# Transformer layer: causal attention and top-2 expert feed-forward, four sequences

A Trainium2 kernel in raw Bass, and a series of changes to it. Each change is traced through the code, then its result is given.

A Python list, `SCHED`, holds every part of the layer, and each engine's program walks that one list and runs its own share of each part. Sixteen attention units (four heads of one batch each) go through twelve score steps; 36 maxima per unit are taken ahead of time, and their negations are placed in every fourth row of `qT` by the `rows` parts. Routing runs beside unit 1, token rows are scattered to `xs` in DRAM, and eleven groups of expert blocks run in units 4 to 14. PSUM results rotate over three `aux` banks and two `sc` pairs, apart from the value sums and the setup transpose of `small` in `ov`. Semaphore targets such as `D_AFTER`, `AUXI` and `PAIRI` are computed from `SCHED`, so they follow the parts when the list changes.

## The inputs

The reference program's inputs, by name, type and shape:

~~~text
L0_attn_x: float32 [4, 1024, 128]
L0_attn_w_qkv: float32 [128, 384]
L0_attn_w_proj: float32 [128, 128]
L0_attn_b_proj: float32 [128]
L0_ffn_Wg: float32 [8, 128]
L0_ffn_W1: float32 [8, 128, 512]
L0_ffn_b1: float32 [8, 512]
L0_ffn_W2: float32 [8, 512, 128]
L0_ffn_b2: float32 [8, 128]
~~~

## The kernel

This version passes the check below. Parts that the changes do not touch are left out, as marked.

~~~python
from contextlib import ExitStack
import concourse.bass as bass
import numpy as np
from concourse import mybir
F32 = mybir.dt.float32
F32R = mybir.dt.float32r
BF16 = mybir.dt.bfloat16
I32 = mybir.dt.int32
ACT = mybir.ActivationFunctionType
ALU = mybir.AluOpType
AX = mybir.AxisListType
B, T, C = 4, 1024, 128
TOK = B * T
P = 128
NT = TOK // P
TPB = T // P
H, D = 16, 8
HG = 4
G4 = H // HG
UNITS = B * G4
E, I = 8, 512
CH = I // P
W = 512
EPS = 1e-5
SCALE = float(D) ** -0.5
LOW = -3.0e38
MASKED = -1.0e30
BK = 256
TOPK = 2
NBLK = (TOPK * TOK - E) // BK + E
GB = 4
FILL = 384
SLOTS = NBLK * BK
XW = C + 1
SPARE = 6
BACK = TOPK * TOK + SPARE * P
THR = TOK // BK
VD = D + 1
VPAD = 32
K_ID, K_MASK, K_U, K_ONE = 0, P, P + W, 2 * P + W
K_RANK = 3 * P + W
K_THR = K_RANK + E
K_LOWER = K_THR + THR
K_BLK = K_LOWER + E * E
K_DEST = K_BLK + NBLK
CONSTS = K_DEST + TOPK * NT + SPARE
SUB = [(0, j, P * j, W - P * j) for j in range(4)] + [(1, j, W, W) for j in range(4)] + \
      [(1, j, P * j, T - P * j) for j in range(4, TPB)]
NS = len(SUB)
DIAG = [s for s, (c, j, q, n) in enumerate(SUB) if q == P * j]
MAXES = [[(0, 0, P, 0), (2, 0, 3 * P, 0)], [(3, 0, W, 0)], [(1, 0, 2 * P, 0), (5, W, 2 * P, 0)]] + \
        [[(i, 0, W, 1)] for i in range(4, TPB)] + [[(4, W, P, 0), (6, W, 3 * P, 0)], [(7, W, W, 0)]]
NM = HG * len(MAXES)
HALF_M = HG * 3
EARLY_M = 18
FFN_UNIT = list(range(4, UNITS - 1))
GROUP_OF = {u: f for f, u in enumerate(FFN_UNIT)}
NGRP = len(FFN_UNIT)
FIRST = [NBLK * f // NGRP for f in range(NGRP + 1)]
VG_TILES = [[TPB * b + t for t in x] for b in range(B) for x in ((0, 1, 2), (3, 4, 5), (6, 7))]
NORM_TILES = [range(0, 4), range(4, 8)] + [range(TPB * b, TPB * b + TPB) for b in range(1, B)]
PIECES = 13
BESIDE_M = 3
ROUTE = 12
def blocks_of(f):
    return range(FIRST[f], FIRST[f + 1])
def uses(f, i):
    return sum(FIRST[g + 1] - FIRST[g] > i for g in range(f + 1))
def user_before(f, i):
    for g in range(f - 1, -1, -1):
        if FIRST[g + 1] - FIRST[g] > i:
            return g, FIRST[g] + i
    return None
def sent(lane, f):
    return len(range(lane, BK // P * FIRST[f], SPARE))
def half_of(f, i):
    return [b for b in blocks_of(f) if (b - FIRST[f]) // 2 == i]
def maxima():
    return [("max", n, m) for n in range(UNITS) for m in range(NM)]
def with_negations(group):
    return list(group) + [("negate", x[1], int(x[2] == NM - 1)) for x in group if x[2] in (HALF_M - 1, NM - 1)]
def setup_parts():
    parts = [("stats", 0), ("stats", 1), ("weights",), ("norm", 0), ("norm", 1), ("warm", -1, -3, 20)]
    parts += [("xt", 0), ("warm", -1, -2, 5), ("xt", 1), ("warm", -1, -1, 6)]
    parts += [("qk", 0, j, c) for c in range(2) for j in range(2)]
    parts += [("relay", 0)] + [("fetch", e) for e in range(E)] + [("relay", 1)]
    parts += [("vg", 0), ("stats", 2), ("norm", 2), ("vg", 1), ("vg", 2), ("stats", 3), ("norm", 3)]
    parts.append(("warm", -1, 0, 20))
    for i in range(0, EARLY_M, 2):
        parts += [("warm", -1, i + 1, 3)] + with_negations(maxima()[i:i + 2])
        if i + 2 == HALF_M:
            parts.append(("rows", 0, 0))
    return parts
BESIDE = {
    (0, 0): [("relay", 2), ("w1", 0), ("clear", 0), ("clear", 1)],
    (0, 1): [("xt", 2), ("w1", 1), ("clear", 2)],
    (0, 2): [("xt", 3), ("w1", 2), ("w1_out", 0), ("clear", 3)],
    (0, 3): [("vg", 3), ("w1", 3), ("w1_out", 1), ("clear", 4)],
    (0, 4): [("vg", 4), ("stats", 4), ("norm", 4), ("w1_out", 2), ("clear", 5)],
    (0, 5): [("vg", 5), ("xt", 4), ("w1_out", 3), ("clear", 6)],
    (0, 6): [("xt", 5), ("vg", 6), ("clear", 7)],
    (0, 7): [("vg", 7), ("w1", 4), ("clear", 8)],
    (0, 8): [("vg", 8), ("xt", 6), ("w1", 5), ("clear", 9)],
    (0, 9): [("xt", 7), ("vg", 9), ("w1", 6), ("w1_out", 4), ("clear", 10)],
    (0, 10): [("vg", 10), ("w1", 7), ("w1_out", 5), ("clear", 11)],
    (0, 11): [("vg", 11), ("w1_out", 6), ("clear", 12)],
    (1, 0): [("route", 0), ("w1_out", 7)],
    (1, 1): [("route", 1), ("route", 2)],
    (1, 2): [("route", 3)],
    (1, 3): [("route", 4), ("gate",), ("prefix",)],
    (1, 4): [("route", 5)],
    (1, 5): [("route", 6)],
    (1, 6): [("route", 7)],
    (1, 7): [("route", 8)],
    (1, 8): [("route", 9), ("route", 10)],
    (1, 9): [("route", 11)],
}
def row_phase(n, s, maxima):
    low, high = [x for x in maxima if x[2] % HG < 2], [x for x in maxima if x[2] % HG >= 2]
    first = [(low, 1), (high, 0)] if len(low) >= len(high) else [(high, 0), (low, 1)]
    parts = []
    for beside, half in first:
        parts += beside[:1] + [("scores", n, s, half)] + beside[1:]
    return parts
def counts(n):
    if n in GROUP_OF:
        rest = NM - BESIDE_M * len(blocks_of(GROUP_OF[n]))
        return [rest * (i + 1) // NS - rest * i // NS for i in range(NS)]
    first = {0: [6, 6, 6], 2: [6, 6, 6]}.get(n, [4, 4, 4])
    rest = {0: 24, 1: 18, UNITS - 1: 0}.get(n, 24)
    return first + [rest * (i + 1) // 9 - rest * i // 9 for i in range(9)]
def unit_parts(n, stream):
    parts, f, nf = [], GROUP_OF.get(n), GROUP_OF.get(n + 1)
    late_rows = []
    def take(count):
        group = with_negations([next(stream) for _ in range(count)])
        late_rows.extend(("rows",) + x[1:] for x in group if x[0] == "negate")
        return group
    def late_values():
        if n > 0:
            parts.extend([("values", n - 1, NS - 1), ("evacuate", n - 1, 1)])
    if n >= 1 and n + 2 < UNITS:
        parts.append(("relay", n + 2))
    if f is not None:
        for b in blocks_of(f):
            parts.append(("hidden", f, b))
            if b - FIRST[f] == 1:
                late_values()
            parts.extend(take(BESIDE_M))
        if f + 1 < NGRP:
            parts.append(("load_up", f + 1))
    subs = [(b, u) for b in blocks_of(f) for u in range(BK // P)] if f is not None else []
    step_of = (2, 3, 4, 5, 7, 8) if len(subs) == 6 else range(2, 2 + len(subs))
    for s in range(NS):
        due, late_rows[:] = list(late_rows), []
        group = take(counts(n)[s])
        parts.append(("step", n, s))
        only = [x for x in group if x[0] == "max"]
        parts.extend(row_phase(n, s, only[:4]))
        parts.extend(x for x in group if x not in only[:4])
        if s == 0 and f is None:
            late_values()
        if s > 0:
            parts.append(("values", n, s - 1))
        parts.extend(due)
        parts.extend(BESIDE.get((n, s), []))
        if s == 1 and n > 0:
            parts.append(("turn", n - 1, 1))
        if subs and s - 1 in step_of:
            parts.append(("send", f) + subs[step_of.index(s - 1)])
        if subs and s in step_of:
            parts.append(("down", f) + subs[step_of.index(s)])
        if s == 4:
            parts.append(("evacuate", n, 0))
        if s == 3 and n % G4 == 0 and n > 0:
            parts.append(("columns", n // G4 - 1, 1))
        if s == 6:
            parts.append(("turn", n, 0))
        if s in (5, 7) and (n == 6 or (n % G4 == 0 and n > G4)):
            parts.append(("project", 0 if n == 6 else n // G4 - 1, s // 2 - 2))
        if s in (2, 3, 4, 5) and n % G4 == 1 and n // G4 + 1 < B:
            parts.append(("qk", n // G4 + 1, s % 2, s // 2 - 1))
        if s == 8 and n % G4 == G4 - 1:
            parts.append(("columns", n // G4, 0))
        if s == 11 and n == UNITS - 1:
            parts.append(("project", B - 1, 0))
        if s == 9 and f is not None and f + 1 < NGRP:
            parts.append(("load_down", f + 1))
        if nf is not None and s == 8:
            parts.append(("load_rows", nf))
            if nf == 0:
                parts.extend([("reload",), ("load_up", 0), ("load_down", 0)])
        if nf is not None and s in (10, 11):
            parts.append(("rows_in", nf, s - 10))
        step = NS * n + s - (NS + 10)
        if 0 <= step < 22:
            parts.extend([("scatter", 0, 0)] * (TOPK * NT * (step + 1) // 22 - TOPK * NT * step // 22))
        if n == UNITS - 1 and s == 0:
            parts.extend(("fetch_back", b) for b in range(B))
        if n == UNITS - 1 and s in (2, 4, 6, 8):
            b = (2, 4, 6, 8).index(s)
            parts.append(("combine", b))
            if b < B - 1:
                parts.append(("store", b, 0))
    parts.extend(late_rows)
    return parts
def aim(n, s):
    if (n, s) == (0, 0):
        return 0
    return 2900 if n in GROUP_OF else 3300 if n == UNITS - 1 else 4000
def array_use(part):
    what = part[0]
    if what == "scores":
        return SUB[part[2]][3] // 2
    if what == "values":
        return 4 * SUB[part[2]][3]
    if what == "max":
        return W // 4
    return {"turn": 1024, "xt": 1024, "columns": 1024, "rows_in": 1024, "project": 2048, "down": 2048, "rows": 256,
            "qk": 3 * W, "vg": 9 * (C + E), "hidden": 12 * BK}.get(what, 0)
def fill(parts):
    out = []
    for i, x in enumerate(parts):
        if x[0] != "step":
            out.append(x)
            continue
        end = next((j for j in range(i + 1, len(parts)) if parts[j][0] == "step" or parts[j][0] == "hidden"), len(parts))
        n, s = x[1:]
        short = aim(n, s) - sum(array_use(y) for y in parts[i:end])
        if short > 0:
            out.append(("warm", n, s, -(-short // FILL)))
    return out
def schedule():
    parts, stream = setup_parts(), iter(maxima()[EARLY_M:])
    for n in range(UNITS):
        parts += unit_parts(n, stream)
    n = UNITS - 1
    parts += [("store", B - 1, 0), ("values", n, NS - 1), ("warm", n, NS, 4), ("evacuate", n, 1), ("turn", n, 1),
              ("warm", n, NS + 1, 4), ("columns", B - 1, 1), ("warm", n, NS + 2, 3), ("project", B - 1, 1),
              ("store", B - 1, 1)]
    parts = fill(parts)
    scatters = iter([(t, k) for k in range(TOPK) for t in range(NT)])
    return [("scatter",) + next(scatters) if x[0] == "scatter" else x for x in parts]
SCHED = schedule()
FREES = {"xt": "D", "qk": "D", "vg": "A", "max": "D", "prefix": "D", "rows": "A", "turn": "D", "columns": "A",
         "project": "D", "rows_in": "D", "down": "D"}
AUX = [x for x in SCHED if x[0] in FREES]
AUXI = {x: i for i, x in enumerate(AUX)}
NEXT_AUX = {x: next((y for y in SCHED[i:] if y[0] in FREES), None) for i, x in enumerate(SCHED) if x[0] == "warm"}
D_AFTER = {x: sum(FREES[y[0]] == "D" for y in AUX[:i + 1]) for i, x in enumerate(AUX)}
A_AFTER = {x: sum(FREES[y[0]] == "A" for y in AUX[:i + 1]) for i, x in enumerate(AUX)}
PAIRS = [x for x in SCHED if x[0] in ("scores", "hidden")]
PAIRI = {x: i for i, x in enumerate(PAIRS)}
HIGH = {x: i for i, x in enumerate(x for x in SCHED if x[0] in ("xt", "qk", "rows_in"))}
NORMS = {x: i for i, x in enumerate(x for x in SCHED if x[0] == "norm")}
STATS = {x: i for i, x in enumerate(x for x in SCHED if x[0] == "stats")}
XT = {x: i for i, x in enumerate(x for x in SCHED if x[0] == "xt")}
VALS = {x: i for i, x in enumerate(x for x in SCHED if x[0] == "values")}
EVAC = {x: i for i, x in enumerate(x for x in SCHED if x[0] == "evacuate")}
SELS = {x: i for i, x in enumerate(x for x in SCHED if x[0] == "scores" and x[2] in DIAG)}
TURNS = {x: i for i, x in enumerate(x for x in SCHED if x[0] == "turn")}
PROJ = {x: i for i, x in enumerate(x for x in SCHED if x[0] == "project")}
ROWS = {x: i for i, x in enumerate(x for x in SCHED if x[0] == "rows")}
RELAYS = [x for x in SCHED if x[0] == "relay"]
LAST_MAX = {(n, c): max(D_AFTER["max", n, m] for m in (range(HALF_M) if c == 0 else range(HALF_M, NM)))
            for n in range(UNITS) for c in range(2)}
PACED = {x: [y for y in SCHED[:i] if y[0] == "scores"][-1] for i, x in enumerate(SCHED)
         if x[0] == "scatter" and any(y[0] == "scores" for y in SCHED[:i])}
def both(table, n, s):
    return max(table["scores", n, s, half] for half in range(2)) + 1
def relays(n):
    return 16 * (6 + 7 * (n // 3))
def wait(eng, sem, value):
    if value > 0:
        eng.wait_ge(sem, value)
def bcast(ap, n):
    return ap.unsqueeze(len(ap.shape)).to_broadcast([*ap.shape, n])
def mid(ap, n):
    return ap.unsqueeze(1).to_broadcast([ap.shape[0], n, ap.shape[1]])
def layer_kernel(nc, x, w_qkv, w_proj, b_proj, Wg, W1, b1, W2, b2, consts, out):
    ctx = ExitStack()
    with ctx:
        def sb(name, shape, dt=F32):
            return ctx.enter_context(nc.sbuf_tensor(name, shape, dt))
        def sem(name):
            return ctx.enter_context(nc.semaphore(name))
# ... lines 287 to 291 left out
        blk_no = cst[0:1, K_BLK:K_BLK + NBLK]
        dest = [cst[:, K_DEST + NT * k:K_DEST + NT * k + NT] for k in range(TOPK)]
        spare = cst[:, K_DEST + TOPK * NT:K_DEST + TOPK * NT + SPARE]
        wall = sb("wall", [P, 3 * C + E])
        wh, wl = sb("wh", [P, 3 * C + E], F32R), sb("wl", [P, 3 * C + E], F32R)
        wp, bp = sb("wp", [P, C]), sb("bp", [P, C])
        smallT = sb("smallT", [P, 72])
        b1T, wgT = smallT[:, 0:32], smallT[:, 64:72]
        xrow = sb("xrow", [P, NT, XW])
        xn = xrow[:, :, 0:C]
        xh, xl = sb("xh", [P, TOK], F32R), sb("xl", [P, TOK], F32R)
# ... lines 303 to 306 left out
        zero = cmask[:, 0:C]
        v = sb("v", [P, NT * H * VD + VPAD])
        probs = sb("probs", [P, 2, HG, W])
        maxes, mrow = sb("maxes", [P, TPB, 2, HG]), sb("mrow", [P, 4, HG])
# ... lines 311 to 321 left out
        ysb = sb("ysb", [P, 2 * GB, C])
        r12 = sb("r12", [P, TOPK, NT])
        posi, eb = sb("posi", [P, TOPK, NT], I32), sb("eb", [1, NBLK], I32)
        w1_in = hid[:, :, :, :].rearrange("p a b c -> p (a b c)").rearrange("p (e i) -> p e i", i=I)
        zrow = ysb[:, :, :].rearrange("p a c -> p (a c)")[:, 0:SPARE * XW].rearrange("p (v c) -> p v c", c=XW)
# ... lines 327 to 331 left out
        def gtile(i):
            return tmp[:, i * NT * E:(i + 1) * NT * E].rearrange("p (t e) -> p t e", e=E)
        norms = tmp[:, 6 * NT * E:]
        stats, meanvar = (norms[:, a * NT:(a + k) * NT].rearrange("p (t s) -> p t s", s=k) for a, k in ((0, 6), (6, 2)))
        rstd, veps = norms[:, 8 * NT:9 * NT], norms[:, 9 * NT:10 * NT]
        logits, eq, first1, rest, first2, slotv = (gtile(i) for i in range(6))
        scan = [attnT[:, 416 * i:416 * i + 416].rearrange("p (t e) -> p t e", e=E) for i in range(2)]
        tmp2 = xsin[:, :, :].rearrange("p t c -> p (t c)")
# ... lines 340 to 346 left out
        sc = [ctx.enter_context(nc.psum_tensor(f"sc{i}", [P, 2, W], F32)) for i in range(2)]
        aux = [ctx.enter_context(nc.psum_tensor(f"aux{i}", [P, W], F32)) for i in range(3)]
        ov = ctx.enter_context(nc.psum_tensor("ov", [P, W], F32))
        w1_scr = nc.dram_tensor("w1_scr", [E, P, 2 * I], F32, kind="Internal").ap()
        b_scr = nc.dram_tensor("b_scr", [E, P, CH + C], F32, kind="Internal").ap()
        xs = nc.dram_tensor("xs", [SLOTS, XW], F32, kind="Internal").ap()
        ys = nc.dram_tensor("ys", [BACK, C], F32, kind="Internal").ap()
# ... lines 354 to 363 left out
        cnt_ready, dlt_ready, ex_ready, slots_ready = sem("cnt_ready"), sem("dlt_ready"), sem("ex_ready"), sem("slots_ready")
        scattered, reloaded, based, gathered = sem("scattered"), [sem(f"reloaded{b}") for b in range(B)], sem("based"), [sem(f"gathered{b}") for b in range(B)]
        relayed = [sem(f"relayed{i}") for i in range(3)]
        aux_ready, aux_d, aux_a, high_done = sem("aux_ready"), sem("aux_d"), sem("aux_a"), sem("high_done")
# ... lines 368 to 376 left out
        def bank(part):
            return aux[AUXI[part] % 3]
        def pair(part):
            return sc[PAIRI[part] % 2]
        @block.sync
        def _(sp):
# ... lines 383 to 396 left out
            for part in SCHED:
                what = part[0]
                if what == "relay":
                    n = part[1]
                    i, rows = n % 3, slice(32 * (n % G4), 32 * (n % G4) + 32)
                    if n < 3:
                        sp.wait_ge(zeroed, 7)
                    else:
                        sp.wait_ge(sc_ready, both(PAIRI, n - 3, NS - 1))
                    if n % G4 == 0:
                        sp.wait_ge(aux_d, D_AFTER["qk", n // G4, 1, 1])
                    for r in range(3):
                        sp.dma_start(kT[i][r:P:4, :].bitcast(F32), (kqh, kql, kqh)[r][rows, 0, :].bitcast(F32)) \
                            .then_inc(relayed[i], 16)
                        if n == 0:
                            continue
                        sp.dma_start(qT[i][r:P:4, :].bitcast(F32), (kqh, kqh, kql)[r][rows, 1, :].bitcast(F32)) \
                            .then_inc(relayed[i], 16)
                    if n >= 3:
                        sp.dma_start(qT[i][3:P:4, :].bitcast(F32), mid(zero[0:32, :], T // P)).then_inc(relayed[i], 16)
                elif what == "fetch":
                    e = part[1]
                    sp.dma_start(w1_in[:, e, :], W1[e]).then_inc(w1_loaded, 16)
                elif what == "clear":
                    i = part[1]
                    sp.wait_ge(zrow_zero, 1)
                    sp.wait_ge(dest_set, 2)
                    sp.dma_start(xs.rearrange("(g v p) c -> g p v c", p=P, v=SPARE)[i], zrow).then_inc(xs_zero, 16)
                elif what == "rows":
                    n, c = part[1:]
                    sp.wait_ge(aux_a, A_AFTER[part])
                    sp.dma_start(qT[n % 3][3:P:4, W * c:W * c + W].bitcast(F32), mT[:, :].bitcast(F32)) \
                        .then_inc(rows_set[c], 16)
                elif what == "w1_out":
                    e = part[1]
                    sp.wait_ge(w1l_done, e + 1)
                    sp.dma_start(w1_scr[e], w1b[e % GB][:, :, :].bitcast(F32).rearrange("p a i -> p (a i)")) \
                        .then_inc(w1_stored, 16)
                elif what == "reload":
                    sp.wait_ge(scattered, 16 * TOPK * NT)
                    for b in range(B):
                        sp.dma_start(res[:, TPB * b:TPB * b + TPB, :], x_v[:, b]).then_inc(reloaded[b], 16)
                elif what == "load_rows":
                    f = part[1]
                    if f == 0:
                        sp.wait_ge(scattered, 16 * TOPK * NT)
                    else:
                        sp.wait_ge(aux_ready, AUXI["rows_in", f - 1, 1] + 1)
                        sp.wait_ge(back_ready, f)
                    sp.dma_start(xsin[:, 0:2 * len(blocks_of(f)), :],
                                 xs[BK * FIRST[f]:BK * FIRST[f + 1]].rearrange("(t p) c -> p t c", p=P)) \
                        .then_inc(rows_loaded, 16)
                elif what == "load_up":
                    f = part[1]
                    if f == 0:
                        sp.wait_ge(slots_ready, 1)
                        sp.wait_ge(w1_stored, 16 * E)
                    for i, b in enumerate(blocks_of(f)):
                        if user_before(f, i):
                            sp.wait_ge(sc_ready, PAIRI[("hidden",) + user_before(f, i)] + 1)
                        experts[b] = sp.value_load(eb[0:1, b:b + 1], min_val=0, max_val=E - 1)
                        sp.dma_start(w1b[i][:, :, :].bitcast(F32).rearrange("p a i -> p (a i)"),
                                     w1_scr[bass.ds(experts[b], 1)].rearrange("o p f -> p (o f)")) \
                            .then_inc(up_loaded[i], 16)
                elif what == "load_down":
                    f = part[1]
                    if f == 0:
                        sp.wait_ge(b_stored, 32)
                    for i, b in enumerate(blocks_of(f)):
                        if user_before(f, i):
                            sp.wait_ge(aux_d, D_AFTER[("down",) + user_before(f, i) + (1,)])
# ... lines 468 to 471 left out
                elif what == "fetch_back":
# ... lines 473 to 475 left out
                    sp.wait_ge(aux_ready, AUXI["qk", B - 1, 1, 1] + 1)
                    rows = ys[TOPK * T * b:TOPK * T * (b + 1)].rearrange("(t p k) c -> k p t c", p=P, k=TOPK)
                    for k in range(TOPK):
                        sp.dma_start(yg[k][:, TPB * b:TPB * b + TPB, :], rows[k]).then_inc(gathered[b], 16)
                elif what == "store":
                    b, c = part[1:]
                    tiles = range(TPB) if b < B - 1 else range(4 * c, 4 * c + 4)
                    if b < B - 1:
                        sp.wait_ge(comb2_done, b + 1)
                    else:
                        sp.wait_ge(aux_d, D_AFTER["project", b, c])
                    t0, m = tiles[0], len(tiles)
# ... lines 488 to 490 left out
        def _(pool):
# ... lines 492 to 499 left out
            for part in SCHED:
                what = part[0]
                if what == "stats":
# ... lines 503 to 510 left out
                    if i == 1:
# ... lines 512 to 514 left out
                        nc.gpsimd.tensor_copy(xrow[:, :, C], dest[0]).then_inc(dest_set, 1)
                elif what == "norm" and part[1] > 1:
                    i = part[1]
                    pool.wait_ge(rstd_ready, i + 1)
# ... lines 519 to 526 left out
                elif what == "w1":
                    e = part[1]
                    pool.wait_ge(w1h_done, e + 1)
                    nc.gpsimd.tensor_tensor(w1b[e % GB][:, 1, :], w1_in[:, e, :], w1b[e % GB][:, 0, :].bitcast(F32),
                                            ALU.subtract).then_inc(w1l_done, 1)
                elif what == "scatter":
                    t, k = part[1:]
                    if part in PACED:
# ... lines 535 to 539 left out
                    if (t, k) == (0, 1):
                        pool.wait_ge(scattered, 16 * NT)
                        nc.gpsimd.tensor_copy(xrow[:, :, C], dest[1]).then_inc(dest_set, 1)
                        pool.wait_ge(dest_set, 3)
                    nc.gpsimd.indirect_dma_start(
                        out=xs[:, :], out_offset=bass.IndirectOffsetOnAxis(ap=posi[:, k, t:t + 1], axis=0),
                        in_=xrow[:, t, :], in_offset=None).then_inc(scattered, 16)
                elif what == "scores" and part[2] in DIAG:
                    s, half = part[2:]
                    pool.wait_ge(sc_done, PAIRI[part] + 1)
                    block_ = probs[:, s % 2, 2 * half:2 * half + 2, 0:P]
                    nc.gpsimd.affine_select(out=block_, in_=block_, compare_op=ALU.is_ge, fill=0.0, base=0,
                                            pattern=[[0, 2], [1, P]], channel_multiplier=-1).then_inc(sel_done, 1)
                elif what == "load_up":
                    f = part[1]
                    if f <= B:
                        b = f - 1
                        if b >= 0:
# ... lines 558 to 560 left out
                            for c in range(2):
                                dst = res[:, TPB * b + 4 * c:TPB * b + 4 * c + 4, :]
                                nc.gpsimd.tensor_tensor(dst, dst, mid(bp[:, :], 4), ALU.add).then_inc(based, 1)
                elif what == "rows_in" and part[2] == 1:
                    f = part[1]
                    subs = BK // P * len(blocks_of(f))
# ... lines 567 to 579 left out
        def _(act):
# ... lines 581 to 585 left out
            one = kT[0][:, 0:1].bitcast(F32)
            nc.scalar.copy(v[:, :], one.to_broadcast([P, NT * H * VD + VPAD])).then_inc(v_ones, 1)
            for part in SCHED:
                what = part[0]
# ... lines 590 to 618 left out
                elif what == "w1":
# ... lines 620 to 624 left out
                    nc.scalar.copy(w1b[e % GB][:, 0, :], w1_in[:, e, :]).then_inc(w1h_done, 1)
                elif what == "gate":
                    act.wait_ge(dlt_ready, 1)
                    nc.scalar.activation(ex, dlt, ACT.Exp).then_inc(ex_ready, 1)
                elif what == "rows":
                    act.wait_ge(aux_ready, AUXI[part] + 1)
                    i = ROWS[part]
                    for c in range(2):
                        before = sum(1 for x, k in ROWS.items() if k < i and x[2] == c)
                        wait(act, rows_set[c], 16 * before)
                    nc.scalar.copy(mT[:, :].bitcast(F32R), bank(part)[:, 0:P]).then_inc(aux_a, 1)
                elif what == "scores":
# ... lines 637 to 641 left out
                    elif n > 0:
                        act.wait_ge(pv_done, VALS["values", n - 1, NS - 2 + s] + 1)
                    nc.scalar.activation(probs[:, s % 2, 2 * half:2 * half + 2, 0:cols], pair(part)[:, :, 0:cols],
                                         ACT.Exp).then_inc(sc_done, 1)
                elif what == "hidden":
# ... lines 647 to 650 left out
                    if user_before(f, i):
                        act.wait_ge(aux_ready, AUXI[("down",) + user_before(f, i) + (1,)] + 1)
                    else:
                        act.wait_ge(w1l_done, E)
                    for ch in range(CH):
# ... lines 656 to 659 left out
                elif what == "evacuate":
                    n, c = part[1:]
                    act.wait_ge(pv_done, VALS["values", n, 3 if c == 0 else NS - 1] + 1)
                    if ("turn", n - 1, c) in TURNS:
                        act.wait_ge(aux_ready, AUXI["turn", n - 1, c] + 1)
# ... lines 665 to 677 left out
        def _(pe):
            def aux_free(part):
                i = AUXI[part] - 3
                if i >= 0:
                    if FREES[AUX[i][0]] == "D":
                        pe.wait_ge(aux_d, D_AFTER[AUX[i]])
                    else:
                        pe.wait_ge(aux_a, A_AFTER[AUX[i]])
            def split_product(out_, wh_, wl_, mh, ml):
                nc.tensor.matmul(out_, wh_, mh, start=True, stop=False)
                nc.tensor.matmul(out_, wh_, ml, start=False, stop=False)
                return nc.tensor.matmul(out_, wl_, mh, start=False, stop=True)
            def split_tokens(dst, tok):
                nc.tensor.matmul(dst, xh[:, tok], wh[:, 2 * C:3 * C + E], start=True, stop=False)
                nc.tensor.matmul(dst, xh[:, tok], wl[:, 2 * C:3 * C + E], start=False, stop=False)
                return nc.tensor.matmul(dst, xl[:, tok], wh[:, 2 * C:3 * C + E], start=False, stop=True)
            pe.wait_ge(c_loaded, 16)
            pe.wait_ge(s_loaded, 32)
            nc.tensor.transpose(ov[:, 0:P], small, ident).then_inc(smallT_ready, 1)
            for part in SCHED:
# ... lines 698 to 722 left out
                elif what == "max":
# ... lines 724 to 728 left out
                    for i, k0, cols, _ in MAXES[s]:
                        last_ = nc.tensor.matmul(bank(part)[:, at:at + cols], qT[n % 3][rows, P * i:P * i + P],
                                                 kT[n % 3][rows, k0:k0 + cols], start=True, stop=True)
                        at += cols
                    last_.then_inc(aux_ready, 1)
                elif what == "rows":
                    pe.wait_ge(mneg_ready, ROWS[part] + 1)
                    nc.tensor.transpose(bank(part)[:, 0:P], mneg[:, :, :, :].rearrange("p h d t -> p (h d t)"), ident) \
                        .then_inc(aux_ready, 1)
                elif what == "prefix":
                    pe.wait_ge(cnt_ready, 1)
                    nc.tensor.matmul(bank(part)[:, 0:E], upper, cnt8, start=True, stop=True)
                    nc.tensor.matmul(bank(part)[:, E:2 * E], ones, cnt8, start=True, stop=True).then_inc(aux_ready, 1)
                elif what == "scores":
                    n, s, half = part[1:]
# ... lines 744 to 747 left out
                    for h in (2 * half, 2 * half + 1):
                        rows = slice(32 * h, 32 * h + 32)
                        last_ = nc.tensor.matmul(pair(part)[:, h % 2, 0:cols], kT[n % 3][rows, P * j:P * j + P],
                                                 qT[n % 3][rows, q:q + cols], start=True, stop=True)
                    last_.then_inc(sc_ready, 1)
                elif what == "values":
                    n, s = part[1:]
                    c, j, q, cols = SUB[s]
                    if j == 0 and ("evacuate", n - 1 + c, 1 - c) in EVAC:
                        pe.wait_ge(ot_evac, EVAC["evacuate", n - 1 + c, 1 - c] + 1)
                    if s in DIAG:
                        pe.wait_ge(sel_done, both(SELS, n, s))
                    else:
                        pe.wait_ge(sc_done, both(PAIRI, n, s))
                    for h in range(HG):
                        at = H * VD * (TPB * (n // G4) + j) + VD * (HG * (n % G4) + h)
                        last_ = nc.tensor.matmul(ov[32 * h:32 * h + 32, W - cols:W], v[:, at:at + 32],
                                                 probs[:, s % 2, h, 0:cols], start=(j == 0),
                                                 stop=(j == (3 if c == 0 else TPB - 1)))
                    last_.then_inc(pv_done, 1)
                elif what == "warm":
# ... lines 769 to 827 left out
        def _(dve):
            links = [0]
            def link(ins):
                links[0] += 1
                ins.then_inc(chain, 1)
                dve.wait_ge(chain, links[0])
            def best(top, rank, values_):
                link(nc.vector.reduce_max(top, values_, axis=AX.X))
                link(nc.vector.tensor_tensor(eq, values_, bcast(top, E), ALU.is_equal))
                link(nc.vector.tensor_tensor(eq, eq, mid(rank8, NT), ALU.mult))
                link(nc.vector.reduce_max(rank, eq, axis=AX.X))
            def route(step):
                pre, tot = cnts[:, 0:E], cnts[:, E:2 * E]
                if step == 0:
# ... lines 842 to 858 left out
                elif step == 5:
                    dve.wait_ge(aux_d, D_AFTER["prefix",])
                    link(nc.vector.tensor_tensor(nbc, bcast(tot, THR), mid(thr, E), ALU.is_gt))
                    link(nc.vector.reduce_sum(nb, nbc, axis=AX.X))
# ... lines 863 to 887 left out
            def low_part(part, dst, high, cols):
                dve.wait_ge(high_done, HIGH[part] + 1)
                nc.vector.tensor_tensor(dst, bank(part)[:, 0:cols], high.bitcast(F32), ALU.subtract).then_inc(aux_d, 1)
            def negated_maxima(n, c):
                i = 2 * n + c
                dve.wait_ge(aux_d, LAST_MAX[n, c])
                wait(dve, aux_ready, AUXI["rows", n, 0] + 1 if c else (AUXI["rows", n - 1, 1] + 1 if n else 0))
                nc.vector.reduce_max(mrow[:, :, :], maxes[:, 4 * c:4 * c + 4].rearrange("p t s h -> p t h s"),
                                     axis=AX.X).then_inc(mrow_done, 1)
# ... lines 897 to 904 left out
            for part in SCHED:
# ... lines 906 to 991 left out
                elif what == "combine":
                    b = part[1]
                    dve.wait_ge(gathered[b], 16 * TOPK)
                    if b < B - 1:
                        dve.wait_ge(aux_d, D_AFTER["project", b, 1])
# ... lines 997 to 1006 left out
_INS = ["L0_attn_x", "L0_attn_w_qkv", "L0_attn_w_proj", "L0_attn_b_proj", "L0_ffn_Wg", "L0_ffn_W1", "L0_ffn_b1",
# ... lines 1008 to 1022 left out
def kernel(**inputs):
# ... lines 1024 to 1027 left out
    for name in _INS:
        a = np.ascontiguousarray(inputs[name])
        arrays[f"in_{name}"] = a
        args.append(nc.dram_tensor(f"in_{name}", a.shape, mybir.dt.from_np(a.dtype), kind="ExternalInput").ap())
    arrays["shape_consts"] = shape_constants()
    args.append(nc.dram_tensor("shape_consts", (P, CONSTS), F32, kind="ExternalInput").ap())
    args.append(nc.dram_tensor("out_0", (B, T, C), F32, kind="ExternalOutput").ap())
# ... lines 1035 to 1038 left out
~~~

## The check

Each version is built for the chip and then run in the instruction-level simulator with its race detector on. The run must end, and the outputs must be finite and agree with the reference within bounds. A version can fail by a data race (a PSUM bank conflict among them), a semaphore race, a deadlock, NaN or inf, wrong values, a read of memory that it has not written, or a refusal by the build. The simulator fills memory that was never written with NaN and refuses most reads of bytes that still belong to an earlier tile.

## Change 1, to the kernel above

~~~diff
--- before.py
+++ after.py
@@ -107,8 +107,8 @@
     (1, 0): [("route", 0), ("w1_out", 7)],
     (1, 1): [("route", 1), ("route", 2)],
     (1, 2): [("route", 3)],
-    (1, 3): [("route", 4), ("gate",), ("prefix",)],
-    (1, 4): [("route", 5)],
+    (1, 3): [("route", 4), ("gate",)],
+    (1, 4): [("prefix",), ("route", 5)],
     (1, 5): [("route", 6)],
     (1, 6): [("route", 7)],
     (1, 7): [("route", 8)],
@@ -126,9 +126,9 @@
     if n in GROUP_OF:
         rest = NM - BESIDE_M * len(blocks_of(GROUP_OF[n]))
         return [rest * (i + 1) // NS - rest * i // NS for i in range(NS)]
-    first = {0: [6, 6, 6], 2: [6, 6, 6]}.get(n, [4, 4, 4])
+    first = {0: [9, 9], 2: [9, 9]}.get(n, [6, 6])
     rest = {0: 24, 1: 18, UNITS - 1: 0}.get(n, 24)
-    return first + [rest * (i + 1) // 9 - rest * i // 9 for i in range(9)]
+    return first + [rest * (i + 1) // 10 - rest * i // 10 for i in range(10)]
 def unit_parts(n, stream):
     parts, f, nf = [], GROUP_OF.get(n), GROUP_OF.get(n + 1)
     late_rows = []
~~~

The change moves `("prefix",)` from step (1, 3) to step (1, 4), ahead of `("route", 5)`, and makes `counts` spread each early unit's maxima over two leading steps and ten others. Two things are to be checked: whether `route(5)` reads `cnts` only after the prefix drain counted in `aux_d`, and whether every `rows` part still writes its half of `qT` before the scores that read it.

`BESIDE[(1, 4)]` is now `[("prefix",), ("route", 5)]`, and every engine walks `SCHED` in that order. Step 5 of `route` opens with `dve.wait_ge(aux_d, D_AFTER["prefix",])` and only then reads `tot`, a slice of `cnts`. `FREES` marks prefix "D", and `D_AFTER` is counted from the changed list, prefix included. The read therefore follows the drain, and the wait points one part back, so it can be met.

The counts still total 42, 30, 42 and 36 for units 0 to 3, and 12 for unit 15. Units 0 and 2 enter with 18 maxima done and finish with 9 + 9; units 1, 3 and 15 enter with 24 and finish with 6 + 6. In these five units the `negate` of half 1 lands at s = 1, and `late_rows` puts its `rows` part at s = 2. Scores read half 1 from s = 4 on. The twelfth maximum of units 1, 3 and 4 falls at s = 6 of the unit before, and that of unit 2 at s = 8. Their half 0 rows stand at s = 7 or 9, ahead of the unit that reads them.

Verdict: it passes the check.

Result: the version passed the check.

## Change 2, on top of change 1

~~~diff
--- before.py
+++ after.py
@@ -184,17 +184,18 @@
             parts.append(("columns", n // G4, 0))
         if s == 11 and n == UNITS - 1:
             parts.append(("project", B - 1, 0))
+        if (n, s) in ((2, 4), (2, 8)):
+            parts.append(("load_up", 0) if s == 4 else ("load_down", 0))
+        if f == 0 and s % 3 == 0:
+            parts.append(("reload", s // 3))
         if s == 9 and f is not None and f + 1 < NGRP:
             parts.append(("load_down", f + 1))
         if nf is not None and s == 8:
             parts.append(("load_rows", nf))
-            if nf == 0:
-                parts.extend([("reload",), ("load_up", 0), ("load_down", 0)])
         if nf is not None and s in (10, 11):
             parts.append(("rows_in", nf, s - 10))
-        step = NS * n + s - (NS + 10)
-        if 0 <= step < 22:
-            parts.extend([("scatter", 0, 0)] * (TOPK * NT * (step + 1) // 22 - TOPK * NT * step // 22))
+        if NS + 10 <= NS * n + s < 3 * NS + 8:
+            parts.extend([("scatter", 0, 0)] * (2 if s in DIAG and n > 1 else 4))
         if n == UNITS - 1 and s == 0:
             parts.extend(("fetch_back", b) for b in range(B))
         if n == UNITS - 1 and s in (2, 4, 6, 8):
@@ -433,8 +434,10 @@
                     sp.dma_start(w1_scr[e], w1b[e % GB][:, :, :].bitcast(F32).rearrange("p a i -> p (a i)")) \
                         .then_inc(w1_stored, 16)
                 elif what == "reload":
-                    sp.wait_ge(scattered, 16 * TOPK * NT)
-                    for b in range(B):
+                    b = part[1]
+                    if b == 0:
+                        sp.wait_ge(scattered, 16 * TOPK * NT)
+                    if True:
                         sp.dma_start(res[:, TPB * b:TPB * b + TPB, :], x_v[:, b]).then_inc(reloaded[b], 16)
                 elif what == "load_rows":
                     f = part[1]
~~~

The change issues the first `load_up` and `load_down` during unit 2, splits `reload` into one part per batch during unit 4, and distributes the scatters by a new rule. Two things are to be checked: whether the scatter parts total exactly the `TOPK * NT` that `scattered` is waited for, and whether each `reloaded[b]` can be reached before Pool's `load_up` additions to `res` need it.

The scatter window `NS + 10 <= NS * n + s < 3 * NS + 8` covers steps 22 to 43, and `DIAG` is s = 0 to 3 and 8 to 11. Unit 1 gives 2 steps of 4, since `n > 1` is false: 8. Unit 2 gives 8 steps of 2 and 4 of 4: 32. Unit 3, s = 0 to 7, gives 4 of 2 and 4 of 4: 24. The sum is 64, which is `TOPK * NT`, so the iterator is used exactly and `scattered` reaches 1024. The early `load_up` 0 keeps its waits for `slots_ready` and for all eight `w1_out` stores, the last of which stands at (1, 0), and `load_down` 0 keeps its wait for `b_stored`.

Pool adds to batch `b = f - 1` at `load_up` f. For f = 2, 3, 4 those parts stand ahead of the steps of units 5, 6, 7, after the reloads at s = 3, 6, 9 of unit 4. For f = 1 the part stands just before step (4, 0), where `("reload", 0)` is. SP still gets there: its `load_up` 1 waits only for `sc_ready` of group 0's hidden blocks, which precede that part on every list, and `scattered` was already awaited at `load_rows` 0. Pool's stop at `load_up` 1 blocks none of this, so all four loads arrive.

Verdict: it passes the check.

Result: the version passed the check.

## Change 3, on top of change 1

~~~diff
--- before.py
+++ after.py
@@ -126,9 +126,9 @@
     if n in GROUP_OF:
         rest = NM - BESIDE_M * len(blocks_of(GROUP_OF[n]))
         return [rest * (i + 1) // NS - rest * i // NS for i in range(NS)]
-    first = {0: [9, 9], 2: [9, 9]}.get(n, [6, 6])
+    first = {0: [6, 6, 6], 2: [6, 6, 6]}.get(n, [4, 4, 4])
     rest = {0: 24, 1: 18, UNITS - 1: 0}.get(n, 24)
-    return first + [rest * (i + 1) // 10 - rest * i // 10 for i in range(10)]
+    return first + [rest * (i + 1) // 9 - rest * i // 9 for i in range(9)]
 def unit_parts(n, stream):
     parts, f, nf = [], GROUP_OF.get(n), GROUP_OF.get(n + 1)
     late_rows = []
~~~

The change restores three leading steps and nine others in `counts` for the maxima, leaving `("prefix",)` at step (1, 4). Two things are to be checked: whether each `negate` and `rows` pair still precedes the scores that read its half of `qT`, and whether the `aux` bank rotation with `aux_d` and `aux_a` stays free of circular waits around the prefix.

Unit 0 enters with 18 maxima done and takes 6, 6, 6; units 1, 3 and 15 enter with 24 and take 4, 4, 4; unit 2 enters with 18 and takes 6, 6, 6. `("max", n, 35)` thus falls at s = 2, its `negate` follows in that step, and `late_rows` places `rows` at s = 3. Scores first read half 1 at s = 4. The twelfth maximum of the next unit falls at s = 7 in units 0, 2 and 3 and at s = 8 in unit 1, so half 0 is placed at s = 8 or 9, a unit ahead of its scores.

Unit 1 takes 2 maxima per step from s = 3. Around the prefix, `AUX` reads `("qk", 1, 1, 0)`, `("max", 2, 2)`, `("max", 2, 3)`, `("prefix",)`, `("qk", 1, 0, 1)`, `("max", 2, 4)`, `("max", 2, 5)`. With three banks, prefix takes the bank of the first entry and `("max", 2, 5)` takes prefix's. Both hand-overs use `aux_d` at a `D_AFTER` value of an earlier part, and DVE drains in the same order. Route 5's wait also points back, so no circle closes.

Verdict: it passes the check.

Result: the version passed the check.

## Change 4, to the kernel above

~~~diff
--- before.py
+++ after.py
@@ -184,6 +184,10 @@
             parts.append(("columns", n // G4, 0))
         if s == 11 and n == UNITS - 1:
             parts.append(("project", B - 1, 0))
+        if (n, s) in ((2, 4), (2, 8)):
+            parts.append(("load_up", 0) if s == 4 else ("load_down", 0))
+        if f == 0 and s % 3 == 0:
+            parts.append(("reload", s // 3))
         if s == 9 and f is not None and f + 1 < NGRP:
             parts.append(("load_down", f + 1))
         if nf is not None and s == 8:
~~~

The change adds `load_up` and `load_down` parts for group 0 in unit 2 and four `reload` parts in unit 4, keeping the existing parts and handlers. Two things are to be checked: whether every `reload` write to `res` is ordered before Pool's additions counted in `based`, and whether the waits on `up_loaded` still match the loads that fill `w1b`.

The reload handler does not read `part[1]`; it loops `for b in range(B)`. The original `("reload",)` at (3, 8) stays, and four more parts follow at s = 0, 3, 6, 9 of unit 4, so `res` is filled five times. Pool's addition for batch 0 stands at `load_up` 1, before (4, 0), and the reload branch has no wait on `based`. That is one fault, but SP issues those reloads only after its `load_up` 1 has waited for `sc_ready` of group 0's hidden blocks.

Those hidden blocks read `w1b` first. `("load_up", 0)` now occurs at (2, 4) and at (3, 8). `user_before(0, i)` is None, so neither waits for a reader, and each adds 16 to `up_loaded[i]`: 32 in all. `uses(0, 0)` is 1, and before the change a single load of 16 came ahead of the first hidden block, so that block can ask for no more than 16.

The load from unit 2 supplies that 16, so PE reads `w1b[0]` while nothing orders the second write before the read: a data race. Group 1 would suffer too, because a target of 32 for its first three blocks can be met without their own weights.

Verdict: it fails with a data race.

Result: the version failed with a data race.

~~~text
RaceCondition: Single-core race (core 0)
READ(w1b0) without proper synchronization with prior op WRITE(w1b0) that updates up_loaded0 to 32, but this READ only waited on up_loaded0 >= 16. The prior op is SDMA packets on HWDGE queue of SP (qSPDynamicHW) engines 0,1,2,3,4,5,6,7,8,9,10,11,12,13,14,15 (#100 on engine 0).
Prior Instruction I-287 :  SP DMACopy out=[dt.float32@w1b0_set:[[1024, 128], [1, 1024]], R64[SP_bcreg0_lo:SP_bcreg0_hi]] in=[dt.float32@w1_scr_set:R[SP_tmp_285][[1024, 128], [1, 1024]], R64[SP_bcreg0_lo:SP_bcreg0_hi]] queue=qSPDynamicHW mode=Copy oob_is_err=True cce_op=AluOpType.bypass single_packet=False ant_dge_precooked=True  update:S[up_loaded0]+=16
[cut]
~~~

## Change 5, on top of change 1

~~~diff
--- before.py
+++ after.py
@@ -107,8 +107,8 @@
     (1, 0): [("route", 0), ("w1_out", 7)],
     (1, 1): [("route", 1), ("route", 2)],
     (1, 2): [("route", 3)],
-    (1, 3): [("route", 4), ("gate",)],
-    (1, 4): [("prefix",), ("route", 5)],
+    (1, 3): [("route", 4), ("gate",), ("prefix",)],
+    (1, 4): [("route", 5)],
     (1, 5): [("route", 6)],
     (1, 6): [("route", 7)],
     (1, 7): [("route", 8)],
~~~

The change returns `("prefix",)` to step (1, 3), after `("gate",)`, while `counts` keeps two leading steps and ten others for the maxima. Two things are to be checked: whether `cnt_ready` can be reached while the tensor queue waits at the prefix, and whether the prefix result stays in its `aux` bank until the drain counted in `aux_d`, under the changed order of maxima.

`route` step 5 starts with `dve.wait_ge(aux_d, D_AFTER["prefix",])`, so the counts that prefix multiplies, `cnt8`, belong to steps 0 to 4. Those steps stand at (1, 0) to (1, 3), and `("route", 4)` is ahead of `("prefix",)` in the same list. While the tensor queue sits at `pe.wait_ge(cnt_ready, 1)`, DVE has only parts ahead of the prefix left before that signal. The tensor engine has already issued its share of them, so `cnt_ready` is reached.

Unit 1 takes 6 and 6, then 1, 2, 2, 2 maxima at s = 2 to 5. `AUX` around the prefix reads `("qk", 1, 0, 0)`, `("max", 2, 1)`, `("max", 2, 2)`, `("prefix",)`, `("qk", 1, 1, 0)`, `("max", 2, 4)`, `("max", 2, 3)`. Step 4 puts 4 before 3 because `row_phase` takes the low heads first on a tie.

Three banks rotate, so the next user of prefix's bank is `("max", 2, 3)`. `aux_free` looks three entries back, finds prefix with `FREES` "D", and waits for `aux_d` at `D_AFTER` of prefix. The result stays until its drain.

Verdict: it passes the check.

Result: the version passed the check.
